# Progress semaphores of the three phases rebased to start from a first increment, with their waits moved to match

A Trainium2 kernel in raw Bass, reviewed for correctness before it was run.

## The reference

~~~python
import numpy as np
import jax
import jax.numpy as jnp
def _softmax(x, axis=-1):
    return jax.nn.softmax(x, axis=axis)
def _gelu(x):
    return jax.nn.gelu(x, approximate=True)
def _silu(x):
    return jax.nn.silu(x)
def _sigmoid(x):
    return jax.nn.sigmoid(x)
def _layernorm(x, axis=-1, eps=1e-05):
    m = jnp.mean(x, axis=axis, keepdims=True)
    v = jnp.var(x, axis=axis, keepdims=True)
    return (x - m) / jnp.sqrt(v + eps)
def _scatter_add(tgt, idx, src, axis=0):
    return tgt.at[idx].add(src)
def _segment_sum(src, seg, n):
    return jax.ops.segment_sum(src, seg, n)
kernel_name = 'mk_decoder_preln_d1_seqx_r4_a7534c'
def setup_inputs(seed: int=0):
    np.random.seed(seed)
    _w = jnp.asarray
    def _rec_inputs():
        import jax
        import jax.numpy as jnp
        _rk = jax.random.key(seed)
        x = -0.0002928 + 1 * jax.random.normal(jax.random.fold_in(_rk, 1), (16, 256, 512), jnp.float32)
        _lenS = 256 - jax.random.randint(jax.random.fold_in(_rk, 7), (16,), 0, max(1, 256 // 4) + 1, jnp.int32)
        _lenS2 = 256 - jax.random.randint(jax.random.fold_in(_rk, 8), (16,), 0, max(1, 256 // 4) + 1, jnp.int32)
        _ctx_2048P = jax.random.normal(jax.random.fold_in(_rk, 11), (16, 16, 512), jnp.float32)
        _ctx_2048c = jax.random.dirichlet(jax.random.fold_in(_rk, 511), 0.3 * jnp.ones((16,), jnp.float32), (16, 256))
        _ctx_2048t = jnp.einsum('bsk,bkd->bsd', _ctx_2048c, _ctx_2048P)
        _ctx_2048t = _ctx_2048t * jax.lax.rsqrt(jnp.mean(jnp.square(_ctx_2048t)) + 1e-12) * 0.953939
        ctx_2048 = -1.39393e-06 + 0.999914 * (_ctx_2048t + 0.3 * jax.random.normal(jax.random.fold_in(_rk, 611), (16, 256, 512), jnp.float32))
        _validS = jnp.arange(256)[None, :] < _lenS[:, None]
        _validS2 = jnp.arange(256)[None, :] < _lenS2[:, None]
        _causal = jnp.tril(jnp.ones((256, 256), dtype=bool))
        mask_Bx1x2048_fk1 = jnp.where(jnp.ones((16, 1, 512), dtype=bool), 1.0, 0.0).astype(jnp.float32)
        return (x, ctx_2048, mask_Bx1x2048_fk1)
    x, ctx_2048, mask_Bx1x2048_fk1 = _rec_inputs()
    def _L0_attn_setup():
        import jax, jax.numpy as jnp
        import numpy as np
        B, SQ, HIDDEN = (2, 512, 512)
        HEADS, GROUPS, KVC = (16, 4, 128)
        HPG = HEADS // GROUPS
        LAYER_INDEX = 1
        SCALE = KVC ** (-0.5)
        key = jax.random.key(seed)
        k1, k2, k3, k4 = jax.random.split(key, 4)
        return {'x': jax.random.normal(k1, (B, SQ, HIDDEN), jnp.float32), 'w_q': jax.random.normal(k2, (HIDDEN, HEADS * KVC), jnp.float32) * 0.02, 'w_kv': jax.random.normal(k3, (HIDDEN, 2 * GROUPS * KVC), jnp.float32) * 0.02, 'w_dense': jax.random.normal(k4, (HEADS * KVC, HIDDEN), jnp.float32) * 0.02}
    _L0_attn_all = _L0_attn_setup()
    _L0_attn_in = {k: v for k, v in _L0_attn_all.items() if k in ('w_q', 'w_kv', 'w_dense')}
    del _L0_attn_all
    def _L0_xattn_setup():
        import math
        import jax, jax.numpy as jnp
        import numpy as np
        SIZE = 256
        HEADS = 16
        HEAD_DIM = SIZE // HEADS
        B, T, S = (2, 512, 512)
        NEG = 1000000.0
        key = jax.random.key(seed)
        ks = jax.random.split(key, 10)
        target = jax.random.normal(ks[0], (B, SIZE, T), dtype=jnp.float32)
        source = jax.random.normal(ks[1], (B, SIZE, S), dtype=jnp.float32)
        target_mask = (jax.random.uniform(ks[2], (B, 1, T)) > 0.1).astype(jnp.float32)
        source_mask = (jax.random.uniform(ks[3], (B, 1, S)) > 0.1).astype(jnp.float32)
        scale = 1.0 / math.sqrt(SIZE)
        Wq = jax.random.normal(ks[4], (SIZE, SIZE), dtype=jnp.float32) * scale
        Wk = jax.random.normal(ks[5], (SIZE, SIZE), dtype=jnp.float32) * scale
        Wv = jax.random.normal(ks[6], (SIZE, SIZE), dtype=jnp.float32) * scale
        bq = jax.random.normal(ks[7], (SIZE,), dtype=jnp.float32) * 0.01
        bk = jax.random.normal(ks[8], (SIZE,), dtype=jnp.float32) * 0.01
        bv = jax.random.normal(ks[9], (SIZE,), dtype=jnp.float32) * 0.01
        return {'target': target, 'source': source, 'target_mask': target_mask, 'source_mask': source_mask, 'Wq': Wq, 'bq': bq, 'Wk': Wk, 'bk': bk, 'Wv': Wv, 'bv': bv}
    _L0_xattn_all = _L0_xattn_setup()
    _L0_xattn_in = {k: v for k, v in _L0_xattn_all.items() if k in ('Wq', 'bq', 'Wk', 'bk', 'Wv', 'bv')}
    del _L0_xattn_all
    def _L0_ffn_setup():
        import jax, jax.numpy as jnp
        import numpy as np
        B, S, H = (2, 512, 512)
        FFN = 256
        E = 8
        TOP_K = 2
        key = jax.random.key(seed)
        ks = jax.random.split(key, 5)
        scale = 0.02
        hidden_states = jax.random.normal(ks[0], (B, S, H), dtype=jnp.float32)
        Wg = jax.random.normal(ks[1], (E, H), dtype=jnp.float32) * scale
        W1 = jax.random.normal(ks[2], (E, FFN, H), dtype=jnp.float32) * scale
        W3 = jax.random.normal(ks[3], (E, FFN, H), dtype=jnp.float32) * scale
        W2 = jax.random.normal(ks[4], (E, H, FFN), dtype=jnp.float32) * scale
        bias = jnp.zeros((E,), dtype=jnp.float32)
        return {'hidden_states': hidden_states, 'Wg': Wg, 'W1': W1, 'W2': W2, 'W3': W3, 'bias': bias}
    _L0_ffn_all = _L0_ffn_setup()
    _L0_ffn_in = {k: v for k, v in _L0_ffn_all.items() if k in ('Wg', 'W1', 'W2', 'W3', 'bias')}
    del _L0_ffn_all
    return {'x': x, 'ctx_2048': ctx_2048, 'mask_Bx1x2048_fk1': mask_Bx1x2048_fk1, 'L0_attn_w_q': _L0_attn_in['w_q'], 'L0_attn_w_kv': _L0_attn_in['w_kv'], 'L0_attn_w_dense': _L0_attn_in['w_dense'], 'L0_xattn_Wq': _L0_xattn_in['Wq'], 'L0_xattn_bq': _L0_xattn_in['bq'], 'L0_xattn_Wk': _L0_xattn_in['Wk'], 'L0_xattn_bk': _L0_xattn_in['bk'], 'L0_xattn_Wv': _L0_xattn_in['Wv'], 'L0_xattn_bv': _L0_xattn_in['bv'], 'L0_ffn_Wg': _L0_ffn_in['Wg'], 'L0_ffn_W1': _L0_ffn_in['W1'], 'L0_ffn_W2': _L0_ffn_in['W2'], 'L0_ffn_W3': _L0_ffn_in['W3'], 'L0_ffn_bias': _L0_ffn_in['bias']}
def reference(x, ctx_2048, mask_Bx1x2048_fk1, L0_attn_w_q, L0_attn_w_kv, L0_attn_w_dense, L0_xattn_Wq, L0_xattn_bq, L0_xattn_Wk, L0_xattn_bk, L0_xattn_Wv, L0_xattn_bv, L0_ffn_Wg, L0_ffn_W1, L0_ffn_W2, L0_ffn_W3, L0_ffn_bias):
    import jax
    import jax.numpy as jnp
    def _L0_attn_ref(x, w_q, w_kv, w_dense):
        import jax, jax.numpy as jnp
        import numpy as np
        B, SQ, HIDDEN = (2, 512, 512)
        HEADS, GROUPS, KVC = (16, 4, 128)
        HPG = HEADS // GROUPS
        LAYER_INDEX = 1
        SCALE = KVC ** (-0.5)
        b, sq, _ = x.shape
        sk = sq
        q = jnp.einsum('bsh,he->bse', x, w_q).reshape(b, sq, GROUPS, HPG, KVC)
        kv = jnp.einsum('bsh,he->bse', x, w_kv)
        k, v = jnp.split(kv, 2, axis=-1)
        k = k.reshape(b, sk, GROUPS, KVC)
        v = v.reshape(b, sk, GROUPS, KVC)
        scores = jnp.einsum('bqgpd,bkgd->bgqpk', q, k) * (SCALE / LAYER_INDEX)
        scores = scores.astype(jnp.float32) * LAYER_INDEX
        causal = jnp.arange(sq)[:, None] >= jnp.arange(sk)[None, :]
        scores = jnp.where(causal[None, None, :, None, :], scores, -jnp.inf)
        probs = jax.nn.softmax(scores, axis=-1).astype(x.dtype)
        ctx = jnp.einsum('bgqpk,bkgd->bqgpd', probs, v).reshape(b, sq, HEADS * KVC)
        return jnp.einsum('bse,eh->bsh', ctx, w_dense)
    def _L0_xattn_ref(target, source, target_mask, source_mask, Wq, bq, Wk, bk, Wv, bv):
        import math
        import jax, jax.numpy as jnp
        import numpy as np
        SIZE = 256
        HEADS = 16
        HEAD_DIM = SIZE // HEADS
        B, T, S = (2, 512, 512)
        NEG = 1000000.0
        b, _, t = target.shape
        s = source.shape[-1]
        q = jnp.einsum('oc,bct->bot', Wq, target) + bq[None, :, None]
        k = jnp.einsum('oc,bcs->bos', Wk, source) + bk[None, :, None]
        v = jnp.einsum('oc,bcs->bos', Wv, source) + bv[None, :, None]
        q = q.reshape(b, HEADS, HEAD_DIM, t)
        k = k.reshape(b, HEADS, HEAD_DIM, s)
        v = v.reshape(b, HEADS, HEAD_DIM, s)
        dot = jnp.einsum('bhdt,bhds->bhts', q, k) / math.sqrt(HEAD_DIM)
        mask = target_mask[:, :, :, None] * source_mask[:, :, None, :]
        dot = mask * dot - (1.0 - mask) * NEG
        amap = jax.nn.softmax(dot, axis=-1) * mask
        out = jnp.einsum('bhts,bhds->bhdt', amap, v)
        return out.reshape(b, HEADS * HEAD_DIM, t)
    def _L0_ffn_ref(hidden_states, Wg, W1, W2, W3, bias):
        import jax, jax.numpy as jnp
        import numpy as np
        B, S, H = (2, 512, 512)
        FFN = 256
        E = 8
        TOP_K = 2
        bsz, seq_len, hidden_dim = hidden_states.shape
        x = hidden_states.reshape(-1, hidden_dim)
        router_logits = x @ Wg.T
        routing_weights = jax.nn.sigmoid(router_logits.astype(jnp.float32))
        scores = routing_weights + bias
        _, top_k_index = jax.lax.top_k(scores, TOP_K)
        top_k_weights = jnp.take_along_axis(routing_weights, top_k_index, axis=1)
        top_k_weights = top_k_weights / top_k_weights.sum(axis=-1, keepdims=True)
        top_k_weights = top_k_weights.astype(x.dtype)
        one_hot = jax.nn.one_hot(top_k_index, Wg.shape[0], dtype=x.dtype)
        expert_w = jnp.einsum('tk,tke->te', top_k_weights, one_hot)
        h1 = jnp.einsum('th,efh->tef', x, W1)
        h3 = jnp.einsum('th,efh->tef', x, W3)
        g = jax.nn.silu(h1) * h3 * expert_w[:, :, None]
        out = jnp.einsum('tef,ehf->th', g, W2)
        return out.reshape(bsz, seq_len, hidden_dim)
    x = x + _L0_attn_ref(_layernorm(x, axis=-1), L0_attn_w_q, L0_attn_w_kv, L0_attn_w_dense)
    x = x + _L0_xattn_ref(_layernorm(x, axis=-1), ctx_2048, mask_Bx1x2048_fk1, mask_Bx1x2048_fk1, L0_xattn_Wq, L0_xattn_bq, L0_xattn_Wk, L0_xattn_bk, L0_xattn_Wv, L0_xattn_bv)
    x = x + _L0_ffn_ref(_layernorm(x, axis=-1), L0_ffn_Wg, L0_ffn_W1, L0_ffn_W2, L0_ffn_W3, L0_ffn_bias)
    return x
_drawn_inputs = setup_inputs
def setup_inputs(seed=0):
    import zlib
    import numpy as np
    out = dict(_drawn_inputs(seed))
    spreads = {'L0_ffn_bias': (0.0, 0.668)}
    factors = {'L0_attn_w_q': 8.0,
     'L0_xattn_bv': 5.805,
     'L0_ffn_Wg': 6.481,
     'L0_ffn_W1': 4.689,
     'L0_ffn_W2': 4.584,
     'L0_ffn_W3': 4.587}
    for name, (base, spread) in spreads.items():
        noise = np.random.default_rng([zlib.crc32(name.encode()), seed]).standard_normal(out[name].shape)
        drawn = base * np.exp(spread * noise) if base else spread * noise
        out[name] = jnp.asarray(drawn.astype(out[name].dtype))
    for name, factor in factors.items():
        out[name] = (out[name] * factor).astype(out[name].dtype)
    return out
~~~

## The kernel before

This version passed the check below.

Parts that the change does not touch are left out, as marked.

~~~python
from contextlib import ExitStack
import concourse.bass as bass
from concourse import mybir
F32 = mybir.dt.float32
F32R = mybir.dt.float32r
BF16 = mybir.dt.bfloat16
ACT = mybir.ActivationFunctionType
ALU = mybir.AluOpType
AX = mybir.AxisListType
P = 128
BANK = 512
LN_EPS = 1e-5
def wait_alone(eng, sem, value, past):
    if not isinstance(value, int):
        value = eng.to_reg(value)
    eng.wait_ge(*past)
    eng.wait_ge(sem, value)
def attention_phase(nc, x_rows, w_q, w_kv, w_dense, x1_rows, TOKENS, HIDDEN, SEQ, HEADS, GROUPS):
    D = P
    HALVES = 2
    G = GROUPS // HALVES
    HPG = HEADS // GROUPS
    NH = G * HPG
    TB = BANK // P
    KT = HIDDEN // P
    PAIRS = TOKENS // BANK
    UNITS = 2 * NH
    SCALE = float(D) ** -0.5
    FILLS = 16
    assert SEQ == 2 * P and FILLS == KT + G + TB // 2 + NH
    QW, KVW = NH * D, 2 * G * D
    NEG = -1.0e30
    with ExitStack() as ctx:
        def sb(name, shape, dt=F32):
            return ctx.enter_context(nc.sbuf_tensor(name, shape, dt))
        def psum(name, shape):
            return ctx.enter_context(nc.psum_tensor(name, shape, F32))
        def sem(name):
            return ctx.enter_context(nc.semaphore("a_" + name))
        wq = [sb(f"wq_{s}", [P, KT, QW], F32R) for s in "hl"]
        wkv = [sb(f"wkv_{s}", [P, KT, KVW], F32R) for s in "hl"]
        wd = [sb(f"wd_{s}", [P, NH, HIDDEN], F32R) for s in "hl"]
        x_in = sb("x_in", [P, TB, HIDDEN])
        acc = sb("acc", [P, TB, HIDDEN])
# ... lines 45 to 50 left out
        pT = [sb(f"pT_{s}", [P, 2, 3 * P], F32R) for s in "hl"]
        cT = [sb(f"cT_{s}", [P, G, HPG, BANK], F32R) for s in "hl"]
        ident = sb("ident", [P, P])
        ident_b = sb("ident_b", [P, P], BF16)
# ... lines 55 to 73 left out
        acc_loaded = sem("acc_loaded")
        stored = sem("stored")
        stats_done = sem("stats_done")
        aggr_done = sem("aggr_done")
# ... lines 78 to 92 left out
        c_high = sem("c_high")
        c_low = sem("c_low")
        d_filled = sem("d_filled")
        d_added = sem("d_added")
        def tokens(rows, pair):
            return rows[pair].rearrange("(n p) h -> p n h", p=P)
        CH = TB * HIDDEN
        def chunks(half):
# ... lines 101 to 105 left out
            for part in range(2):
                out.append(([w[:, :, part * G * D:(part + 1) * G * D] for w in wkv],
                            w_kv[:, (part * GROUPS + half * G) * D:(part * GROUPS + half * G + G) * D]
                            .rearrange("(k p) e -> p k e", p=P)))
            for h0 in range(0, NH, TB):
                r0 = (half * NH + h0) * D
                out.append(([w[:, h0:h0 + TB, :] for w in wd],
                            w_dense[r0:r0 + TB * D, :].rearrange("(k p) e -> p k e", p=P)))
            return out
        NCH = len(chunks(0))
        stage = [x_in, xn]
        def staged(n, like):
            flat = stage[n % 2][:, :, :].rearrange("p n h -> p (n h)")
            k, e = like.shape[1], like.shape[2]
            return flat[:, 0:k * e].rearrange("p (k e) -> p k e", k=k)
        def pairs(eng, half, body):
            with eng.Fori(half * PAIRS, (half + 1) * PAIRS - 1) as t:
                body(t, False)
            body((half + 1) * PAIRS - 1, True)
        with nc.Block() as block:
            @block.sync
            def _(sp):
                for half in range(HALVES):
                    x_base = half * PAIRS
                    for n, ((high, _low), src) in enumerate(chunks(half)):
                        N = half * NCH + n
                        if n >= 2:
                            sp.wait_ge(w_low, N - 1)
                        elif half:
                            sp.wait_ge(proj_low, FILLS * PAIRS)
                            sp.wait_ge(xn_done, half * PAIRS)
                        sp.dma_start(staged(n, high), src).then_inc(w_loaded[n % 2], 16)
                    sp.wait_ge(w_low, (half + 1) * NCH)
                    sp.dma_start(x_in[:], tokens(x_rows, 0)).then_inc(x_loaded, 16)
                    def body(t, last):
                        if not last:
                            wait_alone(sp, xn_done, t + 1, (consts, 6))
                            sp.dma_start(x_in[:], tokens(x_rows, t + 1 - x_base)).then_inc(x_loaded, 16)
                        wait_alone(sp, stored, 16 * t, (consts, 6))
                        rows = x_rows if half == 0 else x1_rows
                        sp.dma_start(acc[:], tokens(rows, t - x_base)).then_inc(acc_loaded, 16)
                        wait_alone(sp, d_added, G * TB * (t + 1), (consts, 6))
                        sp.dma_start(tokens(x1_rows, t - x_base), acc[:]).then_inc(stored, 16)
                    pairs(sp, half, body)
                sp.wait_ge(stored, 16 * HALVES * PAIRS)
            @block.gpsimd
            def _(pool):
                nc.gpsimd.memset(ident[:], 0.0).then_inc(consts, 1)
                nc.gpsimd.memset(causal[:], 0.0).then_inc(consts, 1)
                nc.gpsimd.memset(minus_half[:], -0.5).then_inc(consts, 1)
                pool.wait_ge(consts, 3)
                nc.gpsimd.affine_select(out=ident[:], in_=ident[:], compare_op=ALU.not_equal, fill=1.0, base=0,
                                        pattern=[[-1, P]], channel_multiplier=1).then_inc(consts, 1)
                nc.gpsimd.affine_select(out=causal[:], in_=causal[:], compare_op=ALU.is_ge, fill=NEG, base=0,
                                        pattern=[[-1, P]], channel_multiplier=1).then_inc(consts, 1)
                pool.wait_ge(consts, 5)
                nc.gpsimd.tensor_copy(ident_b[:], ident[:]).then_inc(consts, 1)
                def norm_scale(t):
                    wait_alone(pool, aggr_done, TB * (t + 1), (consts, 6))
                    nc.gpsimd.tensor_scalar(veps[:], mv[:, :, 1], LN_EPS, None, ALU.add).then_inc(veps_done, 1)
                    pool.wait_ge(veps_done, t + 1)
                    nc.gpsimd.tensor_tensor(veps[:], veps[:], minus_half[:], ALU.pow).then_inc(rstd_done, 1)
                for half in range(HALVES):
                    norm_scale(half * PAIRS)
                    def body(t, last):
                        for u in range(UNITS):
                            U = UNITS * t + u
                            s = u % 2
                            wait_alone(pool, rinv_done, U + 1, (consts, 6))
                            nc.gpsimd.tensor_scalar(probs[:, s, 0:P], probs[:, s, 0:P], rinv[:, s, 0:1], None, ALU.mult)
                            nc.gpsimd.tensor_scalar(probs[:, s, P:3 * P], probs[:, s, P:3 * P], rinv[:, s, 1:2], None,
                                                    ALU.mult).then_inc(probs_done, 1)
                            if u == 4 and not last:
                                norm_scale(t + 1)
                    pairs(pool, half, body)
            @block.scalar
            def _(act):
# ... lines 183 to 199 left out
                def context(t, n):
                    act.wait_ge(c_filled, NH * t + n + 1)
                    nc.scalar.activation(cT[0][:, n // HPG, n % HPG, :], ps_c[:], ACT.Copy).then_inc(c_high, 1)
                for half in range(HALVES):
                    for n, ((high, _low), _src) in enumerate(chunks(half)):
                        N = half * NCH + n
                        if half and n == NCH - NH // TB:
                            act.wait_ge(d_filled, G * TB * PAIRS)
                        act.wait_ge(w_loaded[n % 2], 16 * (half * ((NCH + 1 - n % 2) // 2) + n // 2 + 1))
                        nc.scalar.activation(high, staged(n, high), ACT.Copy).then_inc(w_high, 1)
                    prologue(half * PAIRS)
                    values(half * PAIRS)
                    def body(t, last):
                        query(t, 0)
                        for u in range(UNITS):
                            U = UNITS * t + u
# ... lines 216 to 221 left out
                            nc.scalar.activation(probs[:, s, P:3 * P], ps_s[s][:, P:3 * P], ACT.Exp,
                                                 bias=negmax[:, s, 1:2], accum_out=rowsum[:, s, 1:2]).then_inc(exp_done, 1)
                            if u % 2 == 0 and u // 2 + 1 < NH:
                                query(t, u // 2 + 1)
                            if u % 2 == 1 and u >= 3:
# ... lines 227 to 232 left out
                        if not last:
                            for g in range(G):
                                act.wait_ge(proj_filled, FILLS * (t + 1) + KT + g + 1)
                                nc.scalar.activation(kT[0][:, g, :], ps_proj[g % 2][:], ACT.Copy).then_inc(proj_high, 1)
                        context(t, NH - 1)
                        if not last:
                            values(t + 1)
                    pairs(act, half, body)
            @block.vector
            def _(dve):
# ... lines 243 to 272 left out
                    nc.vector.scalar_tensor_tensor(qT[1][:, m % 2, :], ps_proj[m % 2][:], SCALE,
                                                   qT[0][:, m % 2, :].bitcast(F32), ALU.mult,
                                                   ALU.subtract).then_inc(proj_low, 1)
                def pT_low_part(t, u):
                    dve.wait_ge(pT_high, UNITS * t + u + 1)
                    low(pT[1][:, u % 2, :], ps_pT[u % 2][:, 0:3 * P], pT[0][:, u % 2, :]).then_inc(pT_low, 1)
                def c_low_part(t, n):
                    dve.wait_ge(c_high, NH * t + n + 1)
                    low(cT[1][:, n // HPG, n % HPG, :], ps_c[:], cT[0][:, n // HPG, n % HPG, :]).then_inc(c_low, 1)
                def add_dense(t, g, n):
                    if g == 0 and n == 0:
                        dve.wait_ge(acc_loaded, 16 * (t + 1))
                    dve.wait_ge(d_filled, TB * (G * t + g) + n + 1)
                    nc.vector.tensor_tensor(acc[:, n, :], ps_d[:], acc[:, n, :], ALU.add).then_inc(d_added, 1)
                for half in range(HALVES):
                    for n, ((high, lowp), _src) in enumerate(chunks(half)):
                        dve.wait_ge(w_high, half * NCH + n + 1)
                        nc.vector.tensor_tensor(lowp, staged(n, high), high.bitcast(F32), ALU.subtract).then_inc(w_low, 1)
                    t0 = half * PAIRS
                    normalise(t0)
                    apply_norm(t0)
                    xT_low(t0)
                    k_low(t0)
                    for n in range(2):
                        v_low(t0, n)
                    def body(t, last):
                        q_low(t, 0)
                        for u in range(UNITS):
                            U = UNITS * t + u
# ... lines 302 to 309 left out
                            nc.vector.reciprocal(rinv[:, s, :], rowsum[:, s, :]).then_inc(rinv_done, 1)
                            if u % 2 == 0 and u // 2 + 1 < NH:
                                q_low(t, u // 2 + 1)
                            if u % 2 == 1 and u >= 3:
# ... lines 314 to 323 left out
                        if not last:
                            k_low(t + 1)
                        c_low_part(t, NH - 1)
                        if not last:
                            v_low(t + 1, 0)
# ... lines 329 to 335 left out
            def _(pe):
# ... lines 337 to 376 left out
                def scores(t, u):
                    m, b = u // 2, u % 2
                    g, s = m // HPG, u % 2
                    if b == 0:
                        pe.wait_ge(proj_low, FILLS * t + 8 + m + 1)
# ... lines 382 to 385 left out
                                 kT, (slice(None), g, slice(b * SEQ, b * SEQ + n)), True, False)
                        ins = nc.tensor.matmul(ps_s[s][:, c0 + n - P:c0 + n], ident_b[:], causal[:], start=False, stop=True)
                    ins.then_inc(s_filled, 1)
                def transposes(t, u):
                    s = u % 2
                    pe.wait_ge(probs_done, UNITS * t + u + 1)
                    for j in range(3):
                        ins = nc.tensor.transpose(ps_pT[s][:, j * P:(j + 1) * P], probs[:, s, j * P:(j + 1) * P], ident[:])
                    ins.then_inc(pT_filled, 1)
                def values_product(t, u):
                    m, b = u // 2, u % 2
                    g, s = m // HPG, u % 2
                    pe.wait_ge(pT_low, UNITS * t + u + 1)
                    if b == 0:
                        pe.wait_ge(c_low, NH * t + m)
                    vs = slice(g * D, (g + 1) * D)
                    product3(ps_c[:, b * SEQ:(b + 1) * SEQ], v, (slice(None), 2 * b, vs),
                             pT, (slice(None), s, slice(0, 2 * P)), True, False)
                    ins = product3(ps_c[:, b * SEQ + P:(b + 1) * SEQ], v, (slice(None), 2 * b + 1, vs),
                                   pT, (slice(None), s, slice(2 * P, 3 * P)), False, True)
                    if b == 1:
                        ins.then_inc(c_filled, 1)
                def dense(t, g, n):
                    if n == 0:
                        pe.wait_ge(c_low, NH * t + (g + 1) * HPG)
                    pe.wait_ge(d_added, TB * (G * t + g) + n)
                    for j in range(HPG):
                        ins = product3(ps_d[:], cT, (slice(None), g, j, slice(n * P, (n + 1) * P)),
                                       wd, (slice(None), g * HPG + j, slice(None)), j == 0, j == HPG - 1)
                    ins.then_inc(d_filled, 1)
                pe.wait_ge(consts, 6)
                for half in range(HALVES):
                    t0 = half * PAIRS
                    xT_fill(t0)
                    pe.wait_ge(w_low, (half + 1) * NCH)
                    k_fill(t0)
                    for n in range(2):
                        v_fill(t0, n)
                    def body(t, last):
                        for part in range(2):
                            q_fill(t, 0, part)
                        q_fill(t, 1, 0)
                        for u in range(UNITS):
                            scores(t, u)
                            if u % 2 == 0 and u // 2 + 1 < NH:
                                q_fill(t, u // 2 + 1, 1)
                            if u % 2 == 1 and u // 2 + 2 < NH:
                                q_fill(t, u // 2 + 2, 0)
                            if u >= 1:
# ... lines 435 to 454 left out
def cross_attention_phase(nc, x1_seq, context_seq, mask, mask_cols, w_qT, b_q, w_kT, b_k, w_vT, b_v, aux_dram, rinv_dram, x2_seq):
    B, C, T = x1_seq.shape
    DH = 16
    HQ = 4
    QUADS = C // (DH * HQ)
    CT = C // P
    TBL = T // P
    AUX, AUXROWS = 3 * DH, 6
    MAXROW = 96
    NEG4 = -4.0e6
    AUX_STEPS = 11
    TC = T // 32
    FILLS = 10
    PRO = 7
    assert T == BANK and DH == 16 and QUADS == 4 and CT == 2
    with ExitStack() as ctx:
        def sb(name, shape, dt=F32):
            return ctx.enter_context(nc.sbuf_tensor("b_" + name, shape, dt))
        def psum(name, shape):
            return ctx.enter_context(nc.psum_tensor("b_" + name, shape, F32))
        def sem(name):
            return ctx.enter_context(nc.semaphore("b_" + name))
# ... lines 477 to 556 left out
        r_loaded = [sem(f"r_loaded{q}") for q in range(QUADS)]
        o_scaled = sem("o_scaled")
        y_done = sem("y_done")
        xres_clear = sem("xres_clear")
        xres_loaded = sem("xres_loaded")
        y_stored = sem("y_stored")
        ORDER = ["m1", "k0", "q0", "m2", "v0", "v1", "m3", "q1", "k1", "m0"]
        LAST_ORDER = ["m1", "m2", "m3"]
        PRO_ORDER = ["k0", "q0", "v0", "v1", "q1", "k1", "m0"]
# ... lines 566 to 571 left out
        TILES = ["k0", "q0", "q1", "k1"]
# ... lines 573 to 582 left out
        with nc.Block() as block:
# ... lines 584 to 701 left out
            def _(pool):
                nc.gpsimd.memset(ident[:], 0.0).then_inc(consts, 1)
                nc.gpsimd.memset(minus_half[:], -0.5).then_inc(consts, 1)
                nc.gpsimd.memset(stack[:].rearrange("p a b c t -> p (a b c t)").bitcast(F32), 0.0).then_inc(consts, 1)
                pool.wait_ge(consts, 3)
                nc.gpsimd.affine_select(out=ident[:], in_=ident[:], compare_op=ALU.not_equal, fill=1.0, base=0,
                                        pattern=[[-1, P]], channel_multiplier=1).then_inc(consts, 1)
                pool.wait_ge(consts, 4)
                nc.gpsimd.memset(stack[MAXROW:MAXROW + 2, :, 1, :, :].bitcast(F32), 1.0).then_inc(consts, 1)
                pool.wait_ge(consts, 5)
                nc.gpsimd.memset(v_stack[:], 0.0).then_inc(consts, 1)
                pool.wait_ge(consts, 6)
                nc.gpsimd.memset(v_stack[:, :, :, DH:DH + 1], 1.0).then_inc(consts, 1)
                pool.wait_ge(aux_stored, 16)
                nc.gpsimd.memset(x_res, 0.0).then_inc(xres_clear, 1)
                def norm_scale(b):
                    wait_alone(pool, aggr_done, CT * (b + 1), (consts, 7))
                    nc.gpsimd.tensor_scalar(rstd[:], mv[:, :, 1], LN_EPS, None, ALU.add).then_inc(veps_done, 1)
                    pool.wait_ge(veps_done, b + 1)
                    nc.gpsimd.tensor_tensor(rstd[:], rstd[:], minus_half[:], ALU.pow).then_inc(rstd_done, 1)
                def low(dst, full, high, high_sem, n, out_sem):
                    pool.wait_ge(high_sem, n)
                    nc.gpsimd.tensor_tensor(dst, full, high.bitcast(F32), ALU.subtract).then_inc(out_sem, 1)
                def context_low(b):
# ... lines 726 to 728 left out
                def tile_low_part(b, name):
                    n, half = name[0], int(name[1])
                    if not (static(b) and b == 0):
                        pool.wait_ge(stacked[2 * half + 1], 16 * 8 * b)
                    low(tile[n][half][1][:], raw[n][:], tile[n][half][0][:], tile_high, tile_no(b, name) + 1, tile_low)
                def values(b, q):
                    if q == 0:
                        wait_alone(pool, vbias_done, 2 * (b + 1), (consts, 7))
                        wait_alone(pool, mask_col_loaded, 16 * (b + 1), (consts, 7))
                    if not (static(b) and b == 0):
                        wait_alone(pool, o_filled, QUADS * (b - 1) + q + 1, (consts, 7))
                    for k in range(TBL):
                        ins = nc.gpsimd.tensor_scalar(
                            v_stack[:, k, HQ * q:HQ * q + HQ, 0:DH],
                            v_raw[:, k, HQ * DH * q:HQ * DH * (q + 1)].rearrange("p (h d) -> p h d", h=HQ),
                            mask_col[:, k:k + 1], None, ALU.mult)
                    ins.then_inc(v_done, 1)
                def residual(b, g, q):
                    pool.wait_ge(r_loaded[q], 16 * (b + 1))
                    nc.gpsimd.tensor_tensor(r_b[:, q, :], o_sb[:, q, :], r_b[:, q, :], ALU.mult).then_inc(o_scaled, 1)
                    if q == 0:
                        pool.wait_ge(xres_loaded, 16 * HQ * (b + 1))
                        if not (static(b) and b == 0):
                            pool.wait_ge(y_stored, 16 * HQ * b)
                    pool.wait_ge(o_scaled, g + 1)
                    nc.gpsimd.tensor_tensor(y[:, q, :], r_b[:, q, :], x_res[:, q, :], ALU.add).then_inc(y_done, 1)
                pool.wait_ge(consts, 7)
                norm_scale(0)
                context_low(0)
                x_low(0)
                for name in TILES:
                    tile_low_part(0, name)
                for q in range(3):
                    values(0, q)
                def body(b, first, last):
                    g = QUADS * b
                    if not last:
                        norm_scale(b + 1)
                        context_low(b + 1)
                    values(b, 3)
                    if not last:
                        x_low(b + 1)
# ... lines 771 to 785 left out
                    residual(b, g + 2, 2)
                loop(pool, body)
                residual(B - 1, QUADS * B - 1, 3)
            @block.scalar
            def _(act):
# ... lines 791 to 807 left out
                    nc.scalar.activation(tile[n][half][0][:], raw[n][:], ACT.Copy).then_inc(tile_high, 1)
                def negmax_rows(where, b, q):
                    g = QUADS * b + q
                    act.wait_ge(proj_filled, fill_no(where, f"m{q}") + 1)
                    act.wait_ge(nm_stacked, 16 * g)
                    nc.scalar.activation(nm_rows[:], ps_p[0:2 * HQ, :], ACT.Copy).then_inc(nm_rows_done, 1)
                def exps(g, k):
                    for p in range(2):
                        act.wait_ge(e_filled, 8 * g + 2 * k + p + 1)
                        nc.scalar.activation(probs[:, k % 2, 2 * p:2 * p + 2, :], ps_e[p][:], ACT.Exp,
                                             scale=0.25).then_inc(e_done, 1)
                def output(g, q):
                    act.wait_ge(o_filled, g + 1)
                    if not (static(g) and g < QUADS):
                        act.wait_ge(o_scaled, g - QUADS + 1)
                    nc.scalar.activation(o_sb[:, q, :], ps_o[:], ACT.Copy).then_inc(o_out, 1)
                context_high(0)
                x_high(0)
                for name in TILES:
                    tile_high_part(0, name)
                negmax_rows(None, 0, 0)
                def body(b, first, last):
                    g = QUADS * b
                    where = (b, last)
                    exps(g, 0)
                    if not first:
                        output(g - 1, 3)
                    negmax_rows(where, b, 1)
                    if not last:
# ... lines 837 to 1011 left out
            def _(pe):
                ROWS = {"max": MAXROW, "exp": MAXROW + 2}
# ... lines 1014 to 1130 left out
def experts_phase(nc, x2_rows, w_gT, w_13T, w_2T, bias, out_rows):
    GROUPS, GT, HID = x2_rows.shape
    E = w_gT.shape[1]
    FF = w_2T.shape[1]
    HALVES = 2
    GH = GROUPS // HALVES
    TB = GT // P
    NB = GH * TB
    KT = HID // P
    FT = FF // P
    assert GT == BANK and 2 * FF == BANK and HID == BANK
    UNITS = 2 * GH
    PAIRS = E // 2
    with ExitStack() as ctx:
        def sb(name, shape, dt=F32):
            return ctx.enter_context(nc.sbuf_tensor("c_" + name, shape, dt))
        def psum(name, shape):
            return ctx.enter_context(nc.psum_tensor("c_" + name, shape, F32))
        def sem(name):
            return ctx.enter_context(nc.semaphore("c_" + name))
# ... lines 1151 to 1184 left out
        acc_loaded = [sem(f"acc_loaded{g}") for g in range(GH)]
        stored = sem("stored")
        w13_loaded = sem("w13_loaded")
        w2_loaded = sem("w2_loaded")
        w13_high = sem("w13_high")
        w13_low = sem("w13_low")
        w2_high = sem("w2_high")
        w2_low = sem("w2_low")
        stats_done = sem("stats_done")
        aggr_done = sem("aggr_done")
# ... lines 1195 to 1209 left out
        y_filled = sem("y_filled")
        y_added = sem("y_added")
        def group_rows(rows, g):
            return rows[g].rearrange("(n p) h -> p n h", p=P)
        def pairs(eng, half, body):
            with eng.Fori(half * PAIRS, (half + 1) * PAIRS) as t:
                body(t)
        with nc.Block() as block:
            @block.sync
            def _(sp):
                sp.dma_start(wg_raw[:], w_gT.rearrange("(k p) e -> p k e", p=P)).then_inc(small_loaded, 16)
                sp.dma_start(bias_b[:], bias.to_broadcast([P, E])).then_inc(small_loaded, 16)
                for half in range(HALVES):
                    for g in range(GH):
                        if half:
                            sp.wait_ge(stored, 16 * GH)
                        sp.dma_start(acc[:, g * TB:(g + 1) * TB, :], group_rows(x2_rows, half * GH + g)).then_inc(acc_loaded[g], 16)
                    def body(t):
                        for s in range(2):
                            n = 2 * t + s
                            e = n - half * E
                            wait_alone(sp, w13_low, n, (consts, 3))
                            sp.dma_start(raw13[:], w_13T[e].rearrange("(k p) f -> p k f", p=P)).then_inc(w13_loaded, 16)
                            wait_alone(sp, w2_low, n, (consts, 3))
                            sp.dma_start(raw2[:], w_2T[e].rearrange("(k p) h -> p k h", p=P)).then_inc(w2_loaded, 16)
                    pairs(sp, half, body)
                    sp.wait_ge(y_added, UNITS * TB * PAIRS * (half + 1))
                    for g in range(GH):
                        sp.dma_start(group_rows(out_rows, half * GH + g), acc[:, g * TB:(g + 1) * TB, :]).then_inc(stored, 16)
                sp.wait_ge(stored, 16 * GROUPS)
            @block.gpsimd
            def _(pool):
                nc.gpsimd.memset(ident[:], 0.0).then_inc(consts, 1)
                nc.gpsimd.memset(minus_half[:], -0.5).then_inc(consts, 1)
                pool.wait_ge(consts, 2)
                nc.gpsimd.affine_select(out=ident[:], in_=ident[:], compare_op=ALU.not_equal, fill=1.0, base=0,
                                        pattern=[[-1, P]], channel_multiplier=1).then_inc(consts, 1)
                for half in range(HALVES):
                    for g in range(GH):
                        G = half * GH + g
                        pool.wait_ge(aggr_done, TB * (G + 1))
                        nc.gpsimd.tensor_scalar(rstd[:], mv[:, :, 1], LN_EPS, None, ALU.add).then_inc(veps_done, 1)
                        pool.wait_ge(veps_done, G + 1)
                        nc.gpsimd.tensor_tensor(rstd[:], rstd[:], minus_half[:], ALU.pow).then_inc(rstd_done, 1)
            @block.scalar
            def _(act):
# ... lines 1256 to 1263 left out
                for half in range(HALVES):
# ... lines 1265 to 1270 left out
                    def body(t):
                        weights(t, 0)
                        for u in range(UNITS):
                            U = UNITS * t + u
# ... lines 1275 to 1281 left out
                    pairs(act, half, body)
            @block.vector
            def _(dve):
                steps = [0]
                def then(ins):
                    steps[0] += 1
                    ins.then_inc(route, 1)
                    dve.wait_ge(route, steps[0])
                def weights(t, s):
                    n = 2 * t + s
                    dve.wait_ge(w13_high, n + 1)
                    nc.vector.tensor_tensor(w13[s][1][:], raw13[:], w13[s][0][:].bitcast(F32), ALU.subtract).then_inc(w13_low, 1)
                    dve.wait_ge(w2_high, n + 1)
                    nc.vector.tensor_tensor(w2[s][1][:], raw2[:], w2[s][0][:].bitcast(F32), ALU.subtract).then_inc(w2_low, 1)
                dve.wait_ge(wg_high, 1)
                nc.vector.tensor_tensor(wg[1][:], wg_raw[:], wg[0][:].bitcast(F32), ALU.subtract).then_inc(wg_low, 1)
                for half in range(HALVES):
                    for g in range(GH):
                        G = half * GH + g
                        dve.wait_ge(acc_loaded[g], 16 * (half + 1))
                        for n in range(TB):
                            nc.vector.bn_stats(stats[:, n, :], acc[:, g * TB + n, :]).then_inc(stats_done, 1)
                        dve.wait_ge(stats_done, TB * (G + 1))
                        if G:
                            dve.wait_ge(xn_done, G)
                        for n in range(TB):
                            nc.vector.bn_aggr(mv[:, n, :], stats[:, n, :]).then_inc(aggr_done, 1)
                        dve.wait_ge(rstd_done, G + 1)
                        if G:
# ... lines 1311 to 1335 left out
                    then(nc.vector.tensor_reduce(total[:], sig[:], AX.X, ALU.add))
                    then(nc.vector.reciprocal(inv[:], total[:]))
                    then(nc.vector.tensor_tensor(weight[:], sig[:], inv[:, :, None].to_broadcast([P, NB, E]), ALU.mult))
                    def body(t):
                        def add(u):
                            U = UNITS * t + u
                            e = 2 * t + u // GH - half * E
                            g = u % GH
                            for n in range(TB):
                                dve.wait_ge(y_filled, TB * U + n + 1)
                                blk = g * TB + n
                                nc.vector.scalar_tensor_tensor(acc[:, blk, :], ps_y[n % 2][:], w_now[:, u // GH, blk:blk + 1],
                                                               acc[:, blk, :], ALU.mult, ALU.add).then_inc(y_added, 1)
                        weights(t, 0)
                        dve.wait_ge(y_added, TB * UNITS * t)
                        for s in range(2):
                            ins = nc.vector.tensor_copy(w_now[:, s, :], weight[:, :, bass.ds(2 * t + s - half * E, 1)]
                                                        .rearrange("p n o -> p (n o)"))
                        ins.then_inc(w_now_done, 1)
                        dve.wait_ge(w_now_done, t + 1)
                        for u in range(UNITS):
                            U = UNITS * t + u
                            for f in range(FT):
                                dve.wait_ge(gate_done, FT * U + f + 1)
                                if u:
                                    dve.wait_ge(g_low, FT * (U - 1) + f + 1)
                                nc.vector.tensor_tensor(g_full[:, f, :], ps_h[2 * f + 1][:], gate[:, f, :],
                                                        ALU.mult).then_inc(g_done, 1)
                            for f in range(FT):
# ... lines 1365 to 1374 left out
            def _(pe):
                PASSES = ((0, 0), (0, 1), (1, 0))
                pe.wait_ge(consts, 3)
                pe.wait_ge(wg_low, 1)
                for half in range(HALVES):
                    for g in range(GH):
                        G = half * GH + g
                        pe.wait_ge(xn_done, G + 1)
                        for j in range(KT):
                            if G:
                                pe.wait_ge(xT_low, KT * (G - 1) + j + 1)
                            if half and g == 0 and j == 0:
                                pe.wait_ge(g_done, FT * UNITS * PAIRS * half)
                            for n in range(TB):
                                ins = nc.tensor.transpose(ps_h[j][:, n * P:(n + 1) * P], xn[:, n, j * P:(j + 1) * P], ident[:])
                            ins.then_inc(xT_filled, 1)
                    pe.wait_ge(xT_low, KT * GH * (half + 1))
                    if half:
                        pe.wait_ge(ez_done, half)
                    for b in range(NB):
                        for j in range(KT):
                            for i, (a, c) in enumerate(PASSES):
                                ins = nc.tensor.matmul(ps_r[:, b, :], xT[a][:, j, b * P:(b + 1) * P], wg[c][:, j, :],
                                                       start=(j == 0 and i == 0), stop=(j == KT - 1 and i == 2))
                        ins.then_inc(logits_done, 1)
                    def body(t):
                        def up(u):
                            s, g = u // GH, u % GH
                            U = UNITS * t + u
                            if g == 0:
                                pe.wait_ge(w13_low, 2 * t + s + 1)
                            for f in range(FT):
                                if not (u == 0):
                                    pe.wait_ge(g_done, FT * (U - 1) + f + 1)
                                for which in range(2):
                                    c0 = which * FF + f * P
                                    for j in range(KT):
                                        for i, (a, c) in enumerate(PASSES):
                                            ins = nc.tensor.matmul(ps_h[2 * f + which][:], w13[s][a][:, j, c0:c0 + P],
                                                                   xT[c][:, j, g * GT:(g + 1) * GT],
                                                                   start=(j == 0 and i == 0), stop=(j == KT - 1 and i == 2))
                                ins.then_inc(h_filled, 1)
                        def down(u):
                            s = u // GH
                            U = UNITS * t + u
                            if u % GH == 0:
                                pe.wait_ge(w2_low, 2 * t + s + 1)
                            pe.wait_ge(g_low, FT * (U + 1))
                            for n in range(TB):
                                if n < 2 and u == 0:
                                    pe.wait_ge(y_added, TB * U)
                                else:
                                    pe.wait_ge(y_added, TB * U + n - 1)
                                for f in range(FT):
                                    for i, (a, c) in enumerate(PASSES):
                                        ins = nc.tensor.matmul(ps_y[n % 2][:], gT[a][:, u % 2, f, n * P:(n + 1) * P],
                                                               w2[s][c][:, f, :], start=(f == 0 and i == 0),
                                                               stop=(f == FT - 1 and i == 2))
                                ins.then_inc(y_filled, 1)
                        for u in range(UNITS):
                            up(u)
                            if u:
                                down(u - 1)
                        down(UNITS - 1)
                    pairs(pe, half, body)
def decoder_layer(nc, x, context, mask, mask_cols, a_wq, a_wkv, a_wd, x_wq, x_bq, x_wk, x_bk, x_wv, x_bv,
                  f_wg, f_w13, f_w2, f_bias, out):
    B, S, H = x.shape
    GROUPS = 4
    HEADS = a_wq.shape[1] // P
    x1 = nc.dram_tensor("x1", [B, S, H], F32, kind="Internal").ap()
    x2 = nc.dram_tensor("x2", [B, S, H], F32, kind="Internal").ap()
    aux = nc.dram_tensor("mask_rows_split", [B, 6, 2, H], F32, kind="Internal").ap()
    rinv = nc.dram_tensor("row_sum_inverses", [4, 4 * H], F32, kind="Internal").ap()
# ... lines 1449 to 1453 left out
def kernel(**inputs):
# ... lines 1455 to 1458 left out
    B, S, H = a["x"].shape
    C = a["L0_xattn_Wq"].shape[0]
# ... lines 1461 to 1484 left out
    args = [nc.dram_tensor(f"in_{name}", list(arrays[f"in_{name}"].shape), F32, kind="ExternalInput").ap() for name in laid]
    out = nc.dram_tensor("out", [B, S, H], F32, kind="ExternalOutput").ap()
# ... lines 1487 to 1490 left out
~~~

## The change

Several semaphores were waited on with a value that works out to zero on the first trip of a loop. The change gives each of them one opening increment from the engine that owns its count: 16 for the DMA-counted `stored`, 1 for `c_low`, `d_added`, `o_scaled`, `w13_low`, `w2_low` and `y_added`. Every wait on them is raised by the same amount, so the first trip waits for a real increment and later trips wait for the same events as before. No data movement or arithmetic is altered.

~~~diff
--- before.py
+++ after.py
@@ -124,8 +124,9 @@
             body((half + 1) * PAIRS - 1, True)
         with nc.Block() as block:
             @block.sync
             def _(sp):
+                sp.sem_inc(stored, 16)
                 for half in range(HALVES):
                     x_base = half * PAIRS
                     for n, ((high, _low), src) in enumerate(chunks(half)):
                         N = half * NCH + n
@@ -140,15 +141,15 @@
                     def body(t, last):
                         if not last:
                             wait_alone(sp, xn_done, t + 1, (consts, 6))
                             sp.dma_start(x_in[:], tokens(x_rows, t + 1 - x_base)).then_inc(x_loaded, 16)
-                        wait_alone(sp, stored, 16 * t, (consts, 6))
+                        wait_alone(sp, stored, 16 * (t + 1), (consts, 6))
                         rows = x_rows if half == 0 else x1_rows
                         sp.dma_start(acc[:], tokens(rows, t - x_base)).then_inc(acc_loaded, 16)
-                        wait_alone(sp, d_added, G * TB * (t + 1), (consts, 6))
+                        wait_alone(sp, d_added, G * TB * (t + 1) + 1, (consts, 6))
                         sp.dma_start(tokens(x1_rows, t - x_base), acc[:]).then_inc(stored, 16)
                     pairs(sp, half, body)
-                sp.wait_ge(stored, 16 * HALVES * PAIRS)
+                sp.wait_ge(stored, 16 * (HALVES * PAIRS + 1))
             @block.gpsimd
             def _(pool):
                 nc.gpsimd.memset(ident[:], 0.0).then_inc(consts, 1)
                 nc.gpsimd.memset(causal[:], 0.0).then_inc(consts, 1)
@@ -283,8 +284,10 @@
                     if g == 0 and n == 0:
                         dve.wait_ge(acc_loaded, 16 * (t + 1))
                     dve.wait_ge(d_filled, TB * (G * t + g) + n + 1)
                     nc.vector.tensor_tensor(acc[:, n, :], ps_d[:], acc[:, n, :], ALU.add).then_inc(d_added, 1)
+                dve.sem_inc(c_low, 1)
+                dve.sem_inc(d_added, 1)
                 for half in range(HALVES):
                     for n, ((high, lowp), _src) in enumerate(chunks(half)):
                         dve.wait_ge(w_high, half * NCH + n + 1)
                         nc.vector.tensor_tensor(lowp, staged(n, high), high.bitcast(F32), ALU.subtract).then_inc(w_low, 1)
@@ -396,9 +399,9 @@
                     m, b = u // 2, u % 2
                     g, s = m // HPG, u % 2
                     pe.wait_ge(pT_low, UNITS * t + u + 1)
                     if b == 0:
-                        pe.wait_ge(c_low, NH * t + m)
+                        pe.wait_ge(c_low, NH * t + m + 1)
                     vs = slice(g * D, (g + 1) * D)
                     product3(ps_c[:, b * SEQ:(b + 1) * SEQ], v, (slice(None), 2 * b, vs),
                              pT, (slice(None), s, slice(0, 2 * P)), True, False)
                     ins = product3(ps_c[:, b * SEQ + P:(b + 1) * SEQ], v, (slice(None), 2 * b + 1, vs),
@@ -406,10 +409,10 @@
                     if b == 1:
                         ins.then_inc(c_filled, 1)
                 def dense(t, g, n):
                     if n == 0:
-                        pe.wait_ge(c_low, NH * t + (g + 1) * HPG)
-                    pe.wait_ge(d_added, TB * (G * t + g) + n)
+                        pe.wait_ge(c_low, NH * t + (g + 1) * HPG + 1)
+                    pe.wait_ge(d_added, TB * (G * t + g) + n + 1)
                     for j in range(HPG):
                         ins = product3(ps_d[:], cT, (slice(None), g, j, slice(n * P, (n + 1) * P)),
                                        wd, (slice(None), g * HPG + j, slice(None)), j == 0, j == HPG - 1)
                     ins.then_inc(d_filled, 1)
@@ -749,11 +752,12 @@
                     if q == 0:
                         pool.wait_ge(xres_loaded, 16 * HQ * (b + 1))
                         if not (static(b) and b == 0):
                             pool.wait_ge(y_stored, 16 * HQ * b)
-                    pool.wait_ge(o_scaled, g + 1)
+                    pool.wait_ge(o_scaled, g + 2)
                     nc.gpsimd.tensor_tensor(y[:, q, :], r_b[:, q, :], x_res[:, q, :], ALU.add).then_inc(y_done, 1)
                 pool.wait_ge(consts, 7)
+                pool.sem_inc(o_scaled, 1)
                 norm_scale(0)
                 context_low(0)
                 x_low(0)
                 for name in TILES:
@@ -818,9 +822,9 @@
                                              scale=0.25).then_inc(e_done, 1)
                 def output(g, q):
                     act.wait_ge(o_filled, g + 1)
                     if not (static(g) and g < QUADS):
-                        act.wait_ge(o_scaled, g - QUADS + 1)
+                        act.wait_ge(o_scaled, g - QUADS + 2)
                     nc.scalar.activation(o_sb[:, q, :], ps_o[:], ACT.Copy).then_inc(o_out, 1)
                 context_high(0)
                 x_high(0)
                 for name in TILES:
@@ -1227,14 +1231,14 @@
                     def body(t):
                         for s in range(2):
                             n = 2 * t + s
                             e = n - half * E
-                            wait_alone(sp, w13_low, n, (consts, 3))
+                            wait_alone(sp, w13_low, n + 1, (consts, 3))
                             sp.dma_start(raw13[:], w_13T[e].rearrange("(k p) f -> p k f", p=P)).then_inc(w13_loaded, 16)
-                            wait_alone(sp, w2_low, n, (consts, 3))
+                            wait_alone(sp, w2_low, n + 1, (consts, 3))
                             sp.dma_start(raw2[:], w_2T[e].rearrange("(k p) h -> p k h", p=P)).then_inc(w2_loaded, 16)
                     pairs(sp, half, body)
-                    sp.wait_ge(y_added, UNITS * TB * PAIRS * (half + 1))
+                    sp.wait_ge(y_added, UNITS * TB * PAIRS * (half + 1) + 1)
                     for g in range(GH):
                         sp.dma_start(group_rows(out_rows, half * GH + g), acc[:, g * TB:(g + 1) * TB, :]).then_inc(stored, 16)
                 sp.wait_ge(stored, 16 * GROUPS)
             @block.gpsimd
@@ -1292,8 +1296,10 @@
                     dve.wait_ge(w13_high, n + 1)
                     nc.vector.tensor_tensor(w13[s][1][:], raw13[:], w13[s][0][:].bitcast(F32), ALU.subtract).then_inc(w13_low, 1)
                     dve.wait_ge(w2_high, n + 1)
                     nc.vector.tensor_tensor(w2[s][1][:], raw2[:], w2[s][0][:].bitcast(F32), ALU.subtract).then_inc(w2_low, 1)
+                for counted_from_one in (w13_low, w2_low, y_added):
+                    dve.sem_inc(counted_from_one, 1)
                 dve.wait_ge(wg_high, 1)
                 nc.vector.tensor_tensor(wg[1][:], wg_raw[:], wg[0][:].bitcast(F32), ALU.subtract).then_inc(wg_low, 1)
                 for half in range(HALVES):
                     for g in range(GH):
@@ -1346,9 +1352,9 @@
                                 blk = g * TB + n
                                 nc.vector.scalar_tensor_tensor(acc[:, blk, :], ps_y[n % 2][:], w_now[:, u // GH, blk:blk + 1],
                                                                acc[:, blk, :], ALU.mult, ALU.add).then_inc(y_added, 1)
                         weights(t, 0)
-                        dve.wait_ge(y_added, TB * UNITS * t)
+                        dve.wait_ge(y_added, TB * UNITS * t + 1)
                         for s in range(2):
                             ins = nc.vector.tensor_copy(w_now[:, s, :], weight[:, :, bass.ds(2 * t + s - half * E, 1)]
                                                         .rearrange("p n o -> p (n o)"))
                         ins.then_inc(w_now_done, 1)
@@ -1401,9 +1407,9 @@
                         def up(u):
                             s, g = u // GH, u % GH
                             U = UNITS * t + u
                             if g == 0:
-                                pe.wait_ge(w13_low, 2 * t + s + 1)
+                                pe.wait_ge(w13_low, 2 * t + s + 2)
                             for f in range(FT):
                                 if not (u == 0):
                                     pe.wait_ge(g_done, FT * (U - 1) + f + 1)
                                 for which in range(2):
@@ -1417,15 +1423,15 @@
                         def down(u):
                             s = u // GH
                             U = UNITS * t + u
                             if u % GH == 0:
-                                pe.wait_ge(w2_low, 2 * t + s + 1)
+                                pe.wait_ge(w2_low, 2 * t + s + 2)
                             pe.wait_ge(g_low, FT * (U + 1))
                             for n in range(TB):
                                 if n < 2 and u == 0:
-                                    pe.wait_ge(y_added, TB * U)
+                                    pe.wait_ge(y_added, TB * U + 1)
                                 else:
-                                    pe.wait_ge(y_added, TB * U + n - 1)
+                                    pe.wait_ge(y_added, TB * U + n)
                                 for f in range(FT):
                                     for i, (a, c) in enumerate(PASSES):
                                         ins = nc.tensor.matmul(ps_y[n % 2][:], gT[a][:, u % 2, f, n * P:(n + 1) * P],
                                                                w2[s][c][:, f, :], start=(f == 0 and i == 0),
~~~

## The check

The check is the build for the chip, then a run in the instruction-level simulator with its race detector on. The run must end, and the outputs must be finite and agree with the reference within bounds. The ways it can end:

A. it passes
B. a data race: two accesses to the same memory (SBUF, PSUM or DRAM) that nothing orders, a PSUM bank conflict among them
C. a semaphore race: a wait that different increments can meet, or an increment or clear that is not ordered with a wait and can change what the wait sees
D. deadlock or hang: instructions wait on each other for ever, whether the build finds the cycle, the simulator stops, or the run times out
E. NaN or inf turns up in an output or on the way
F. wrong values: finite, but they differ from the reference by more than the check allows
G. a read of memory that was never written or still holds another tile's data, or an access out of bounds
H. the build refuses the kernel: no space, an operand or instruction that the hardware rules do not allow, or a check of the builder such as low-precision accumulation
I. the chip stops the program with an error

## The review, before the run

The data path is untouched, so the review is a count of seven semaphores. A wait left unshifted would release one event early. A wait shifted without its opening increment would hang.

**Attention, `stored`.** `sp.sem_inc(stored, 16)` stands before `for half`, so it runs once. The store of trip t brings the value to 16(t+2). The next trip waits for `16 * (t + 1)` with its own t, which is exactly all earlier stores. With PAIRS = 8 the last wait is 16·17 = 272, equal to 16 + 16 stores of 16. Only one store is in flight at a time, so partial counts cannot mix. In the second half `acc` is reloaded from `x1_rows`, and the same wait still covers the store from the first half.

**Attention, `d_added`.** DVE adds G·TB = 8 per trip. SP waits for `G * TB * (t + 1) + 1`, which is 129 at t = 15, and DVE supplies 1 + 128. PE waits for `TB * (G * t + g) + n + 1`, which is 1 for the first block and 128 for the last. Each value means that the previous block has left `ps_d`.

**Attention, `c_low`.** There are eight increments per trip. `values_product` waits for `NH * t + m + 1`, and `dense` for `NH * t + (g + 1) * HPG + 1`. Both are shifted, and both `dve.sem_inc` calls precede the loop over halves. The first `c_low_part` depends on `c_filled`, which PE gives only after its wait for 1. The opening increment is therefore ordered ahead of the counted ones.

**Cross attention, `o_scaled`.** Pool increments once at the start, then once per quad. After the multiply of quad g the value is g + 2, which `residual` waits for. ScalarE waits for `g - QUADS + 2`. The smallest dynamic case is output g = 3 at b = 1, giving 1, which the opening increment meets. For g = 4 it is 2, so the multiply of quad 0 has read `o_sb`. The reload of `r_b` lies in lines not shown. It has to follow the `y` addition, so `y_done` is its natural guard, not `o_scaled`.

**Experts, `w13_low` and `w2_low`.** SP waits for `n + 1` before overwriting `raw13` and `raw2`, which means n low parts are finished. PE waits for `2 * t + s + 2`, which means 2t + s + 1 are finished. DVE's three opening increments precede its first wait, so SP's first loads cannot stall on a cycle.

**Experts, `y_added`.** With GH = 4, UNITS = 8, TB = 4 and PAIRS = 4, a half adds 128, and SP waits for 129 and then 257. DVE waits for `TB * UNITS * t + 1` before rewriting `w_now`. PE's two branches are `TB * U + 1` and `TB * U + n`. At u = 0, n = 2 that is one addition in this trip, which frees `ps_y[0]`. At u ≥ 1, n = 0 it is TB·U − 1 additions, whose last one read `ps_y[0]` at n = 2.

**Ordering of increments.** Six of the semaphores are raised by one engine only. `stored` is raised by SP and then by DMAs that SP issues after its wait, so no two increments compete for one wait.

**Deadlock.** Every opening increment is at or near the start of its engine's program and behind no wait that depends on it. Pool's follows `consts` and `aux_stored` work that existed before.

**Expressions.** `16 * (t + 1)` and `G * TB * (t + 1) + 1` use the arithmetic the loops already used. Peeled trips pass plain integers.

**Least trust.** The weakest place is `sp.sem_inc(stored, 16)`. It puts a sequencer increment on a DMA-counted semaphore, while the Trainium skill's page "DMA: Bandwidth & Descriptors" asks that such a semaphore be dedicated and zero at first DMA use. The arithmetic holds, since 16 keeps the multiples; only a strict checker would object. The other residue is a wait on one of the seven names in omitted lines; the visible reuse chains need none.

Chances: A 82, B 4, C 5, D 3, E 0.5, F 1, G 0.5, H 3.5, I 0.5.

Forecast: A

## The result

The version passed the check.

## Which parts matter

Each of these was run through the same check:

- the change without its part at lines 128 to 150 (from `for half in range(HALVES):`) of the kernel before: failed with a data race ("RaceCondition: Single-core race (core 0) / WRITE(acc) without proper synchronization with prior op READ(acc) that updates a_stored to 16, but this WRITE only waited on a_stored >= 0. The prior op is SDMA packets on HWDGE queue of SP (qSPDynamicHW) engines 0,1,2,3,4,5,6,7,8,9,10,11,12,13,14,15 (#9 on engine 0). / Prior Instruction I-91 :  SP DMACopy wait:S[a_d_added]>=R[SP_tmp_87] out=[dt.float32@x1_set:R[SP_tmp_84][[512, 128], [65536, 4], [1, 512]], R64[SP_bcreg1_lo:SP_bcreg1_hi]] in=[dt.float32@acc_set:[[2048, 128], [512, 4], [1, 512]], R64[SP_bcreg1_lo")
- the change without its part at lines 822 to 1236 (from `act.wait_ge(o_scaled, g - QUADS + 1)`) of the kernel before: failed with a data race ("RaceCondition: Single-core race (core 0) / WRITE(b_o_sb) without proper synchronization with prior op READ(b_o_sb) which is Pool instruction #1054, but this WRITE is only synchronized with Pool instructions through #1053. / Prior Instruction I-5846 :  PL TensorTensor wait:S[b_r_loaded1]>=240 out=[dt.float32@b_out_tiles_set+512:[[6144, 128], [1, 512]]] in=[dt.float32@b_o_sb_set+512:[[2048, 128], [1, 512]], dt.float32@b_out_tiles_set+512:[[6144, 128], [1, 512]]] op=AluOpType.mult  update:S[b_o_scaled]++1")
- the change without its part at lines 1405 to 1427 (from `pe.wait_ge(w13_low, 2 * t + s + 1)`) of the kernel before: read memory that it had not written, or went out of bounds ("RuntimeError: Attempt to read data for sbuf tensor c_w13_0h (id: 90) accessed memory that's potentially conflicting with /   - b_w_stage (line 475, ")

## Why

The change holds because each of the seven counts moved as a whole. The opening increment stands once, outside every loop over trips, in a program that raises the count anyway. Every visible wait on that semaphore rose by the same amount. A wait for N plus the opening amount then marks the same event that N marked before, on every trip.

**`d_added`.** `dve.sem_inc(d_added, 1)` precedes the loop over halves. DVE then adds G·TB = 8 per trip, so trip 0 ends at 9. SP stores `acc` only after `G * TB * (t + 1) + 1`, which is 9 at t = 0. The run without the part at lines 128 to 150 shows what a missed shift does. The detector says that the store "updates a_stored to 16", so the opening 16 was gone as well. `stored` was therefore back in its old form, which is consistent in itself.

What disagreed was SP's wait of 8 against a count already opened with 1. Seven additions then release the store while the eighth is still to write `acc`. The text does not name the writing instruction, so this is a reading. It fits "only waited on a_stored >= 0": in the lines shown DVE's addition reaches `stored` only through `acc_loaded`, and in the old form the trip 0 load waits for 0. PE's shifted waits on `d_added` were not taken out in any run.

**`o_scaled`.** ScalarE rewrites `o_sb` in quad g after `g - QUADS + 2`. The multiply of quad g − 4 brings the count to 1 + (g − 3), which is that same value. Without the shift, the run reports WRITE(b_o_sb) against a Pool multiply that waits on `b_r_loaded1` for 240. Since 240 = 16·15, that is b = 14, quad 1, so g = 57. Its result raises the count to 59, while an unshifted wait for g = 61 asks for 58. Nothing shows why a trip this late is the one reported. The same part also held the experts' SP waits on `w13_low`, `w2_low` and `y_added`; the first error lies in the second phase and says nothing about those.

**`w13_low`.** PE's `up` waits for `2 * t + s + 2`, which is 2 at the first use, so one low part is done and the high part before it is written. Without the shift the value is 1, and DVE's opening increment alone meets it. The run then read `c_w13_0h` while its bytes still conflicted with `b_w_stage`, which fits PE reading the high part before ScalarE had written it; the text does not name the reader. The part also covers `w2_low` and the `y_added` waits in `down`, which that first error does not reach.

**`stored`.** Trip t waits for `16 * (t + 1)`, which is the opening 16 plus t stores. The final wait is 16·17 = 272. One store is in flight at a time, so partial DMA increments of two stores cannot fill one count.

**`c_low` and `y_added`.** `NH * t + m + 1` means NH·t + m low parts done, so `ps_c` is free. In `down`, `TB * U + n` at n = 2 and u = 0 means one addition in this trip, which frees `ps_y[0]`. Dropping either shift alone is not run.

The opening increments mark no data event, so nothing has to have finished when they land. Dropping one opening increment while its raised waits stay is not run; by the count, the first raised wait would then stand on an event that cannot yet have happened.

## On a chip

The simulator accepted `sp.sem_inc(stored, 16)` on a semaphore that DMAs later count up, while the Trainium skill's page "DMA: Bandwidth & Descriptors" asks that such a semaphore be dedicated and be 0 at its first DMA use. Nothing shown tells how a chip treats that starting value of 16. The waits keep to multiples of 16, which rests on the code.

## The review in hindsight

The forecast was right, and the step that decided it was counting each semaphore from the opening increment and comparing the sum with every visible wait. Its opening rule, "A wait left unshifted would release one event early", is what the three runs with a part left out show: a race on `acc`, a race on `o_sb`, and a read of `c_w13_0h` before it was written.

The least trust went to `sp.sem_inc(stored, 16)` on a DMA-counted semaphore, and the check accepted it. The review also worked out the exact values that the left-out parts break: `G * TB * (t + 1) + 1` for `d_added`, `g - QUADS + 2` for `o_scaled`, and `2 * t + s + 2` for `w13_low`.

One small gap is that it did not say which buffer each shift protects from the opening increment itself. For `w13_low` that is the sharpest case, since a wait for 1 would be met before any weight is loaded.

## What to carry to other kernels

When a semaphore's starting value moves, list every wait on it in every engine and recount each from the new start, because a wait left unshifted after a raise can release its waiter early. The symptom depends on what that event protected: here two of the left-out parts gave data races and one gave a read of memory not yet written. Take extra care with the first wait of a consumer, since the opening increment alone can meet an unshifted value. Count one semaphore at a time, since a group of lines may leave one count consistent and another broken, as with `stored` and `d_added`.
